# Issuing attention scores and the chunk-0 late-key products one step earlier on TensorE in the steady steps, with a new steady PSUM bank table and a moved state update on VectorE

A Trainium2 kernel in raw Bass, reviewed for correctness before it was run.

## The reference

~~~python
import numpy as np
import jax
import jax.numpy as jnp
def _softmax(x, axis=-1):
    return jax.nn.softmax(x, axis=axis)
def _gelu(x):
    return jax.nn.gelu(x, approximate=True)
def _silu(x):
    return jax.nn.silu(x)
def _sigmoid(x):
    return jax.nn.sigmoid(x)
def _layernorm(x, axis=-1, eps=1e-05):
    m = jnp.mean(x, axis=axis, keepdims=True)
    v = jnp.var(x, axis=axis, keepdims=True)
    return (x - m) / jnp.sqrt(v + eps)
def _scatter_add(tgt, idx, src, axis=0):
    return tgt.at[idx].add(src)
def _segment_sum(src, seg, n):
    return jax.ops.segment_sum(src, seg, n)
kernel_name = 'mk_seq_preln_d1_jaxref_r4_5ae320'
def setup_inputs(seed: int=0):
    np.random.seed(seed)
    _w = jnp.asarray
    def _L0_attn_setup():
        import jax, jax.numpy as jnp
        import numpy as np
        B, N, DIM, H, DH = (1, 512, 256, 16, 64)
        EPS = 0.001
        def _split_heads(t):
            b, n, _ = t.shape
            return t.reshape(b, n, H, DH).transpose(0, 2, 1, 3)
        key = jax.random.key(seed)
        ks = jax.random.split(key, 6)
        x = jax.random.normal(ks[0], (B, N, DIM), dtype=jnp.float32)
        scale = 1.0 / np.sqrt(DIM)
        Wq = jax.random.normal(ks[1], (DIM, H * DH), dtype=jnp.float32) * scale
        Wk = jax.random.normal(ks[2], (DIM, H * DH), dtype=jnp.float32) * scale
        Wv = jax.random.normal(ks[3], (DIM, H * DH), dtype=jnp.float32) * scale
        Wo = jax.random.normal(ks[4], (H * DH, DIM), dtype=jnp.float32) * (1.0 / np.sqrt(H * DH))
        bo = jax.random.normal(ks[5], (DIM,), dtype=jnp.float32) * 0.01
        return {'x': x, 'Wq': Wq, 'Wk': Wk, 'Wv': Wv, 'Wo': Wo, 'bo': bo}
    _L0_attn_in = _L0_attn_setup()
    def _L0_ffn_setup():
        import jax, jax.numpy as jnp
        import numpy as np
        BLOCK = 16
        _GRID = jnp.array([0.0, 0.5, 1.0, 1.5, 2.0, 3.0, 4.0, 6.0], dtype=jnp.float32)
        _MID = jnp.array([0.25, 0.75, 1.25, 1.75, 2.5, 3.5, 5.0], dtype=jnp.float32)
        def fp4_quant_dequant(x):
            shape = x.shape
            xb = x.reshape(shape[:-1] + (shape[-1] // BLOCK, BLOCK))
            scale = jnp.max(jnp.abs(xb), axis=-1, keepdims=True) / 6.0
            scale = jnp.maximum(scale, jnp.float32(1e-12))
            xn = xb / scale
            idx = jnp.searchsorted(_MID, jnp.abs(xn))
            q = _GRID[idx] * jnp.sign(xn) * scale
            return q.reshape(shape)
        def fp4_linear(x, w):
            xq = fp4_quant_dequant(x)
            wq = fp4_quant_dequant(w)
            return jnp.einsum('bsk,nk->bsn', xq, wq)
        key = jax.random.key(seed)
        k1, k2, k3, k4 = jax.random.split(key, 4)
        H, I = (256, 704)
        x = jax.random.normal(k1, (4, 1024, H), dtype=jnp.float32)
        w_gate = jax.random.normal(k2, (I, H), dtype=jnp.float32) * 0.02
        w_up = jax.random.normal(k3, (I, H), dtype=jnp.float32) * 0.02
        w_down = jax.random.normal(k4, (H, I), dtype=jnp.float32) * 0.02
        return {'x': x, 'w_gate': w_gate, 'w_up': w_up, 'w_down': w_down}
    _L0_ffn_in = _L0_ffn_setup()
    _d = {'L0_attn_x': _L0_attn_in['x'], 'L0_attn_Wq': _L0_attn_in['Wq'], 'L0_attn_Wk': _L0_attn_in['Wk'], 'L0_attn_Wv': _L0_attn_in['Wv'], 'L0_attn_Wo': _L0_attn_in['Wo'], 'L0_attn_bo': _L0_attn_in['bo'], 'L0_ffn_w_gate': _L0_ffn_in['w_gate'], 'L0_ffn_w_up': _L0_ffn_in['w_up'], 'L0_ffn_w_down': _L0_ffn_in['w_down']}
    _x0 = _d['L0_attn_x']
    _d['L0_attn_x'] = jax.random.normal(jax.random.fold_in(jax.random.key(seed), 1), (16, 512, 256), dtype=_x0.dtype)
    del _x0
    return _d
def reference(L0_attn_x, L0_attn_Wq, L0_attn_Wk, L0_attn_Wv, L0_attn_Wo, L0_attn_bo, L0_ffn_w_gate, L0_ffn_w_up, L0_ffn_w_down):
    def _L0_attn_ref(x, Wq, Wk, Wv, Wo, bo):
        import jax, jax.numpy as jnp
        import numpy as np
        B, N, DIM, H, DH = (1, 512, 256, 16, 64)
        EPS = 0.001
        def _split_heads(t):
            b, n, _ = t.shape
            return t.reshape(b, n, H, DH).transpose(0, 2, 1, 3)
        b, n, _ = x.shape
        q = _split_heads(x @ Wq)
        k = _split_heads(x @ Wk)
        v = _split_heads(x @ Wv)
        q = jax.nn.relu(q) + EPS
        k = jax.nn.relu(k) + EPS
        k_cumsum = jnp.cumsum(k, axis=2)
        context = jnp.cumsum(jnp.einsum('bhnd,bhne->bhnde', k, v), axis=2)
        D_inv = 1.0 / jnp.einsum('bhnd,bhnd->bhn', k_cumsum, q)
        attn = jnp.einsum('bhnd,bhnde,bhn->bhne', q, context, D_inv)
        attn = attn.transpose(0, 2, 1, 3).reshape(b, n, H * DH)
        return attn @ Wo + bo
    def _L0_ffn_ref(x, w_gate, w_up, w_down):
        import jax, jax.numpy as jnp
        import numpy as np
        BLOCK = 16
        _GRID = jnp.array([0.0, 0.5, 1.0, 1.5, 2.0, 3.0, 4.0, 6.0], dtype=jnp.float32)
        _MID = jnp.array([0.25, 0.75, 1.25, 1.75, 2.5, 3.5, 5.0], dtype=jnp.float32)
        def fp4_quant_dequant(x):
            shape = x.shape
            xb = x.reshape(shape[:-1] + (shape[-1] // BLOCK, BLOCK))
            scale = jnp.max(jnp.abs(xb), axis=-1, keepdims=True) / 6.0
            scale = jnp.maximum(scale, jnp.float32(1e-12))
            xn = xb / scale
            idx = jnp.searchsorted(_MID, jnp.abs(xn))
            q = _GRID[idx] * jnp.sign(xn) * scale
            return q.reshape(shape)
        def fp4_linear(x, w):
            xq = fp4_quant_dequant(x)
            wq = fp4_quant_dequant(w)
            return jnp.einsum('bsk,nk->bsn', xq, wq)
        gate = fp4_linear(x, w_gate)
        y = fp4_linear(x, w_up)
        h = jax.nn.silu(gate) * y
        return fp4_linear(h, w_down)
    x = L0_attn_x
    x = x + _L0_attn_ref(_layernorm(x, axis=-1), L0_attn_Wq, L0_attn_Wk, L0_attn_Wv, L0_attn_Wo, L0_attn_bo)
    x = x + _L0_ffn_ref(_layernorm(x, axis=-1), L0_ffn_w_gate, L0_ffn_w_up, L0_ffn_w_down)
    return x
_drawn_inputs = setup_inputs
def setup_inputs(seed=0):
    import zlib
    import numpy as np
    out = dict(_drawn_inputs(seed))
    spreads = {}
    factors = {'L0_attn_bo': 5.269}
    for name, (base, spread) in spreads.items():
        noise = np.random.default_rng([zlib.crc32(name.encode()), seed]).standard_normal(out[name].shape)
        drawn = base * np.exp(spread * noise) if base else spread * noise
        out[name] = jnp.asarray(drawn.astype(out[name].dtype))
    for name, factor in factors.items():
        out[name] = (out[name] * factor).astype(out[name].dtype)
    return out
~~~

## The kernel before

This version passed the check below.

Parts that the change does not touch are left out, as marked.

~~~python
from contextlib import ExitStack
import concourse.bass as bass
from concourse import mybir
ALU = mybir.AluOpType
ACT = mybir.ActivationFunctionType
AX = mybir.AxisListType
F32 = mybir.dt.float32
F32R = mybir.dt.float32r
I32 = mybir.dt.int32
BF16 = mybir.dt.bfloat16
P = 128
HALF = 2
FP4_BLOCK = 16
QK_EPS = 0.001
LN_EPS = 1e-5
SCALE_FLOOR = 1e-12
SQUARE_SCALE = 2.0 ** 11 / 6.0 ** 0.5
SQUARE_SHIFT = 341.0 * 2.0 ** 14
TIE_DOWN = 1.0 - 2.0 ** -22
class Banks:
    def __init__(self, table):
        self.table = table
# ... lines 23 to 36 left out
def build_program(nc, x, Wq, Wk, Wv, Wo, bo, w_gate, w_up, w_down, out):
    SEQS, N, DIM = x.shape
    INNER = Wq.shape[1]
    FFN = w_gate.shape[0]
    DH = 64
    HEADS = INNER // DH
    PAIRS = HEADS // 2
    CHUNKS = N // P
    UNITS = CHUNKS // HALF
    ALL_CHUNKS = SEQS * CHUNKS
    ALL_HALVES = SEQS * UNITS
    KD = DIM // P
    KI = INNER // P
    KF = -(-FFN // P)
    FPAD = KF * P
    FH = FFN // 2
    VW = DH + 1
    XB, HB = DIM // FP4_BLOCK, FFN // FP4_BLOCK
    PAD_BLOCKS = (FPAD - FFN) // FP4_BLOCK
    HALF_PAIRS = PAIRS // 2
    HALF_COLS = HALF_PAIRS * VW
    HQ_GROUPS = [(0, 4), (4, KF)]
    LAST_HQ_GROUPS = [(0, 2), (2, KF)]
    END = ALL_CHUNKS - 2
    LAST = ALL_CHUNKS - 1
    GROUP = 32
    GROUPS = P // GROUP
    SENT_HQ = range(1, END - 3)
    SENT_ATTN = range(CHUNKS, END)
    WARM = CHUNKS
    LATE_HQ = range(1, END - 4, 2)
# ... lines 68 to 70 left out
    with ExitStack() as ctx:
        def sb(name, shape, dt=F32):
            return ctx.enter_context(nc.sbuf_tensor(name, shape, dt))
        def sem(name):
            return ctx.enter_context(nc.semaphore(name))
# ... lines 76 to 105 left out
        attn_away = nc.dram_tensor("attn_away", (P, INNER), F32, kind="Internal").ap()
# ... lines 107 to 124 left out
        hq_away = nc.dram_tensor("hq_away", (P, FPAD), F32, kind="Internal").ap()
        hqT_hi, hqT_lo = sb("hqT_hi", [P, KF, P], F32R), sb("hqT_lo", [P, KF, P], F32R)
        out_sb = sb("out_sb", [P, 2, DIM])
        banks_all = ctx.enter_context(nc.psum_tensor("bank", [P, 8, 512], F32))
# ... lines 129 to 161 left out
        x_amax_ready, x_scale_ready, x_inv_ready, x_scaled_ready = (
            sem("x_amax_ready"), sem("x_scale_ready"), sem("x_inv_ready"), sem("x_scaled_ready"))
        x_square_ready, x_round, x_grid_ready, xq_ready = (
            sem("x_square_ready"), sem("x_round"), sem("x_grid_ready"), sem("xq_ready"))
        xq_turned, xqT_hi_ready, xqT_ready = sem("xq_turned"), sem("xqT_hi_ready"), sem("xqT_ready")
        gate_done, up_done = sem("gate_done"), sem("up_done")
        silu_ready, hid_ready = sem("silu_ready"), sem("hid_ready")
        h_amax_ready, h_scale_ready, h_inv_ready, h_scaled_ready = (
            sem("h_amax_ready"), sem("h_scale_ready"), sem("h_inv_ready"), sem("h_scaled_ready"))
        h_square_ready, h_round, h_grid_ready, hq_ready = (
            sem("h_square_ready"), sem("h_round"), sem("h_grid_ready"), sem("hq_ready"))
        hq_turned, hqT_hi_ready, hqT_ready = sem("hq_turned"), sem("hqT_hi_ready"), sem("hqT_ready")
        attn_copied, hq_copied = sem("attn_copied"), sem("hq_copied")
        attn_blocks_ready, attn_sent, attn_back = (
            sem("attn_blocks_ready"), sem("attn_sent"), sem("attn_back"))
        down_done, out_ready = sem("down_done"), sem("out_ready")
        hq_blocks_ready, hq_sent, hq_back = sem("hq_blocks_ready"), sem("hq_sent"), sem("hq_back")
        out_stored = sems("out_stored", 2)
        def place(g):
            if g < WARM:
                return f"warm{g}"
            return g % CHUNKS if g < END else g - END + CHUNKS
        def unit_place(u, t):
            return place(HALF * (u - 1) + t) if u else "first"
        def hq_groups(n):
            return LAST_HQ_GROUPS if n == LAST else HQ_GROUPS
        def side_by_side(name, g, n):
            k = bank_of[name, place(g), n]
            assert bank_of[name, place(g), n + 1] == k + 1
            return banks_all[:, k:k + 2, 0:HALF_COLS]
        def exists(n, count):
            return 0 <= n < count
        def run_steps(step, even_step=None, odd_step=None):
            for g in range(END):
                (step if g < WARM or not even_step else odd_step if g % 2 else even_step)(*divmod(g, CHUNKS))
        QK_ORDER = [0, 4, 2, 6, 1, 5, 3, 7]
        FIRST_QK_ORDER = [0, 2, 4, 6, 1, 3, 5, 7]
        def qk_tile(u, n):
            return (QK_ORDER if u else FIRST_QK_ORDER)[n]
        first = [("x", "first", 0)] + [("v", "first", n) for n in range(2 * HALF)]
        first += [("qk", "first", n) for n in range(PAIRS)]
        warm = {
            "x": [(0,), (), (4,), ()],
            "scores": [(1, 2), (5, 6), (5, 6), (2, 3, 4, 5)],
            "k": [(3, 4), (7, 0), (7, 0), ()],
            "xq": [(5,), (1,), (1,), (6,)],
            "v": [(6, 7), (2, 3), (2, 3), (7, 0)],
            "kv": [(0, 1), (4, 5), (4, 5), ()],
            "av": [(2, 3, 4, 5), (6, 7, 0, 1), (6, 7, 0, 1), (1, 2, 3, 4)],
            "wo": [(2,), (2,), (5,), (6,)],
            "gate_up": [(7, 0, 1, 2), (0, 1, 2, 3), (3, 4, 5, 6), (3, 4, 5, 6)],
            "late_kv": [(), (3, 4), (2, 3), (0, 1)],
            "qk": [(), (3, 4, 5, 6, 4, 5, 6, 7), (), (6, 7, 0, 1, 7, 0, 1, 2)],
            "down": [(7,), (0,), (2,), (3,)],
        }
        steady = {
            "x": [(0,), (), (7,), ()],
            "scores": [(5, 3), (3, 6), (6, 2), (2, 5, 7, 3)],
            "k": [(1, 6), (4, 7), (0, 1), ()],
            "xq": [(4,), (4,), (5,), (0,)],
            "v": [(2, 7), (5, 0), (7, 3), (6, 0)],
            "kv": [(0, 1), (3, 4), (4, 5), ()],
            "av": [(3, 4, 5, 6), (6, 7, 1, 2), (6, 7, 0, 1), (1, 2, 4, 5)],
            "gate_up": [(7, 4, 5, 0), (7, 3, 5, 2), (5, 3, 6, 4), (4, 5, 3, 7)],
            "late_kv": [(), (1, 2), (3, 4), (0, 1)],
            "qk": [(), (5, 0, 5, 6, 4, 6, 0, 1), (), (7, 3, 7, 1, 6, 1, 2, 4)],
            "wo": [(3,), (2,), (6,), (2,)],
            "down": [(1,), (5,), (2,), (7,)],
        }
        end = {
            "late_kv": [(0, 1), (6, 7)],
            "scores": [(4, 2), (4, 5, 7, 6)],
            "k": [(3, 5)],
            "xq": [(6,), (0,), (2,), (5,)],
            "kv": [(0, 1)],
            "av": [(4, 5, 2, 3), (2, 3, 5, 6)],
            "attn": [(3, 2), (6, 4)],
            "wo": [(1,), (3,)],
            "hq": [(6, 1), (7, 1), (3, 0), (2, 1), (2, 1)],
            "gate_up": [(7, 6, 1, 7), (1, 0, 7, 2), (4, 2, 6, 5), (3, 4, 5, 0)],
            "down": [(4,), (1,), (6,), (3,), (3,)],
        }
        end_banks = {(name, CHUNKS + k, n): at for name, steps in end.items()
                     for k, places in enumerate(steps) for n, at in enumerate(places)}
        steady_banks = {(name, c, n): at for name, steps in steady.items()
                        for c, places in enumerate(steps) for n, at in enumerate(places)}
        warm_banks = {(name, f"warm{g}", n): at for name, steps in warm.items()
                      for g, places in enumerate(steps) for n, at in enumerate(places)}
        bank_of = {**in_turn(first, 8), **warm_banks, **steady_banks, **end_banks}
        bank_of.update({(name, f"warm{g}", n): bank_of["av", f"warm{g}", n] for name in ("attn", "hq")
                        for g in range(WARM) for n in range(2)})
        def key_rows(pair, late):
            at = DH * ((pair >= PAIRS // 2) != late)
            return slice(at, at + DH)
        def query_rows(pair, late):
            at = DH * ((pair % 2 == 1) != late)
            return slice(at, at + DH)
        def probs_cols(pair, odd, late):
            at = 512 * odd + (2 * (pair % (PAIRS // 2)) + late) * DH
            return slice(at, at + DH)
        def early_cols(pair):
            at = pair % 2 * 3 * DH
            return slice(at, at + DH)
        def late_cols(pair):
            at = pair % 2 * 3 * DH + (1 + pair // (PAIRS // 2)) * DH
            return slice(at, at + DH)
        probs_tiles = [probs[:, 6 * DH * n:6 * DH * (n + 1)] for n in range(4)]
        last_probs_tiles = [t[:].rearrange("p h d -> p (h d)")[:, 0:6 * DH]
                            for t in (x_in[0], x_in[1], xn, x_bias[0])]
        state_mid = probs[:, 1024:1024 + PAIRS * VW].rearrange("p (n e) -> p n e", e=VW)
        def key_order(pair):
            return slice(DH, 3 * DH) if pair >= PAIRS // 2 else slice(0, P)
        def key_cols(t, pair, late):
            at = t * P + DH * ((pair >= PAIRS // 2) != late)
            return slice(at, at + DH)
        ffn_jobs = [(which, j, 2 * DIM) for which in ("gate", "up") for j in range(KF // 2)]
        GATE_UP_JOBS = len(ffn_jobs)
        ffn_jobs += [("down", r, FFN) for r in range(KD)]
        JOBS_AT = {(0, "begin"): (0,), (0, "attend"): (1,), (1, "scores"): (2,), (1, "attend"): (3,),
                   (1, "project"): (4,), (1, "out"): (5,), (2, "out"): (6,), (3, "project"): (7,)}
        def jobs_at(g, place):
            return JOBS_AT.get((g, place), ())
        def first_turn_of(job):
            return job if job < GATE_UP_JOBS else GATE_UP_JOBS + (job - GATE_UP_JOBS) * len(HQ_GROUPS)
        w_scales = [h_scale[:], w_scale[:, 0, :], w_scale[:, 1, :], w_scale[:, 2, :]]
        w_stage = [hid[:], h_scaled[:], silu[:].rearrange("p h f -> p (h f)")]
        W_BANKS = [("xq", "warm0", 0), ("gate_up", "warm0", 0), ("xq", "warm1", 0), ("hq", "warm1", 0), ("hq", "warm1", 0), ("hq", "warm1", 0),
                   ("hq", "warm2", 0), ("gate_up", "warm2", 0), ("hq", "warm3", 1), ("hq", "warm3", 0)]
        def ffn_turns(job):
            which, j, _ = job
# ... lines 292 to 312 left out
        POOL_HQ = range(END - 3, END)
        POOL_ATTN = (END,)
# ... lines 315 to 456 left out
        def _(pe):
# ... lines 458 to 492 left out
            def project_v(b, c, u, t):
                for n in range(2):
# ... lines 495 to 503 left out
                    product(dst, lambda kt: xT_lo[:, kt, t, at], lambda kt: wv_hi[:, kt, cols], KD, last=True
                            ).then_inc(v_projected, 1)
            def project_qk(b, c, u, n0, n1):
                pe.wait_ge(xT_ready, 2 * u + 2)
                for n in range(n0, n1):
                    k = banks.take(pe, ("qk", unit_place(u, 1), n), b, qk_relu,
                                   lambda b, n=n: PAIRS * (UNITS * b + c // 2 + 1) + n + 1 if c != "first" else n + 1)
                    for s in range(2):
# ... lines 512 to 518 left out
                    last.then_inc(qk_projected, 1)
            def scores(b, c, g, u):
                t = c % 2
                pe.wait_ge(qk_ready, PAIRS * u + 4)
                to = [banks.take(pe, ("scores", place(g), odd), b, probs_ready,
                                 lambda b, odd=odd: 4 * (CHUNKS * b + c) + 2 * odd + 2) for odd in range(2)]
                for j in range(HALF_PAIRS):
# ... lines 526 to 536 left out
                last.then_inc(scores_done, 4)
            def last_scores(b, c, g, u, parts=range(2)):
                t = c % 2
                for n in parts:
                    pe.wait_ge(qk_ready, PAIRS * u + 4 * (n + 1))
                    to = [banks.take(pe, ("scores", place(g), 2 * n + odd), b, probs_ready,
                                        lambda b, m=2 * n + odd: 4 * (CHUNKS * b + c) + m + 1) for odd in range(2)]
                    for j in (2 * n, 2 * n + 1):
# ... lines 545 to 568 left out
            def keys_by_values(c, kv, late):
# ... lines 570 to 578 left out
                return last
            def late_keys(b, c, g):
                kv = [banks.take(pe, ("late_kv", place(g), n), b, state_ready, lambda b: (CHUNKS - 1) * b + c)
                      for n in range(2)]
                keys_by_values(c - 1, kv, True).then_inc(kv_done, 1)
            def attend(b, c, g, u, between):
# ... lines 585 to 591 left out
                early_keys()
                to = [[banks.take(pe, ("av", place(g), 2 * half + odd), b, attn_ready,
                                  lambda b, half=half: 2 * (CHUNKS * b + c) + half + 1) for odd in range(2)]
                      for half in range(2)]
# ... lines 596 to 604 left out
                for first in (True, False):
                    for half in range(2):
                        if not first:
                            pe.wait_ge(late_keys_done, 2 * ((CHUNKS - 1) * b + c) + half + 1)
                        for pair in range(HALF_PAIRS * half, HALF_PAIRS * (half + 1)):
# ... lines 610 to 613 left out
                for late in (False, True):
                    if not late and c == 0:
                        continue
                    if late:
# ... lines 618 to 631 left out
            def last_attend(b, c, g, u):
# ... lines 633 to 635 left out
                tiles = last_probs_tiles if g == LAST else probs_tiles
                to = [[banks.take(pe, ("av", place(g), 2 * half + odd), b, attn_ready,
                                  lambda b, half=half: 2 * (CHUNKS * b + c) + half + 1) for odd in range(2)]
                      for half in range(2)]
# ... lines 640 to 681 left out
            def project_out(b, c, g):
                k = banks.take(pe, ("wo", place(g), 0), b, x2_ready, lambda b: CHUNKS * b + c + 1)
                dst = bank[k][:, 0:DIM]
                pe.wait_ge(attnT_hi_ready, 2 * (g + 1))
# ... lines 686 to 690 left out
            def turn_xq(b, c, g):
# ... lines 692 to 695 left out
                last.then_inc(xq_turned, 1)
            def gate_up(b, c, g, half):
                cols = slice(half * FH, (half + 1) * FH)
                pe.wait_ge(xqT_hi_ready, g + 1)
                for s, (w_hi, w_lo, done, used) in enumerate(((wg_hi, wg_lo, gate_done, silu_ready),
                                                              (wu_hi, wu_lo, up_done, hid_ready))):
                    k = banks.take(pe, ("gate_up", place(g + 2), 2 * half + s), b, used,
                                   lambda b: 2 * (CHUNKS * b + c - 2) + half + 1)
                    dst = bank[k][:, 0:FH]
                    product(dst, lambda kt: xqT_hi[:, kt, :], lambda kt: w_hi[:, kt, cols], KD, first=True)
                    product(dst, lambda kt: xqT_hi[:, kt, :], lambda kt: w_lo[:, kt, cols], KD)
                    pe.wait_ge(xqT_ready, g + 1)
                    product(dst, lambda kt: xqT_lo[:, kt, :], lambda kt: w_hi[:, kt, cols], KD, last=True
                            ).then_inc(done, 1)
            def turn_hq(b, c, g, n):
                pe.wait_ge(hq_ready, g + 1 + n * (g == LAST))
                if g in POOL_HQ:
                    k = banks.take(pe, ("hq", place(g + 3), n), b, hq_copied,
                                   lambda b: 2 * (CHUNKS * b + c - 3 - POOL_HQ[0]) + n + 1)
                else:
                    k = banks.take(pe, ("hq", place(g + 3), n), b, hqT_ready,
                                   lambda b: 2 * (CHUNKS * b + c - 3) + n + 1)
                k0, k1 = hq_groups(g)[n]
                for kt in range(k0, k1):
                    last = pe.transpose(turn[k][:, kt - k0, :], hq[:, kt * P:(kt + 1) * P], ident[:])
                last.then_inc(hq_turned, 1)
            def down(b, c, g, between=None):
                k = banks.take(pe, ("down", place(g + 3), 0), b, out_ready, lambda b: CHUNKS * b + c - 2)
                dst = bank[k][:, 0:DIM]
                pe.wait_ge(hqT_hi_ready, 2 * (g + 1))
                high, rest = hqT_of(g)
                product(dst, lambda kt: high[:, kt, :], lambda kt: wd_hi[:, kt, :], KF, first=True)
                product(dst, lambda kt: high[:, kt, :], lambda kt: wd_lo[:, kt, :], KF - 1)
                if between:
                    between()
                pe.wait_ge(hqT_ready, 2 * (g + 1))
                product(dst, lambda kt: rest[:, kt, :], lambda kt: wd_hi[:, kt, :], KF, last=True
                        ).then_inc(down_done, 1)
            def idle_products(n, cols):
                for _ in range(n):
                    pe.matmul(bank[bank_of["qk", "first", 2]][:, 0:cols], state_flat[:, 0:P], state_flat[:, 0:cols],
                              start=True, stop=True)
            pe.wait_ge(state_cleared, 1)
            idle_products(3, 512)
            pe.wait_ge(constants_ready, 6)
            turn_x(0, "first", 0)
            idle_products(2, 256)
            project_first_v()
            pe.wait_ge(attn_w_ready, 3)
            project_qk(0, "first", 0, 0, 2)
            pe.wait_ge(attn_w_ready, 4)
            project_qk(0, "first", 0, 2, PAIRS)
            def turn_weights(jobs):
                for job in jobs:
                    pe.wait_ge(ffn_w_quantized, job + 1)
                    for m, (blocks, *_) in enumerate(ffn_turns(ffn_jobs[job])):
                        m += first_turn_of(job)
                        k = banks.take(pe, W_BANKS[m], 0, ffn_w_ready, lambda b, m=m: m + 1)
                        for col, place in blocks:
                            last = pe.transpose(turn[k][:, place, :], hq[:, col:col + P], ident[:])
                        last.then_inc(ffn_w_turned, 1)
            def step(b, c):
                g, u = CHUNKS * b + c, UNITS * b + c // 2
                gated, downed = exists(g - 2, ALL_CHUNKS), exists(g - 3, ALL_CHUNKS)
                project = c % 2 == 1
                def between():
                    if project:
                        project_qk(b, c, u + 1, 0, 1)
                turned_late = g >= WARM and c % 2 == 1
                if c % 2 == 0 and g <= WARM:
                    turn_x(b, c, u + 1)
                turn_weights(jobs_at(g, "begin"))
                if c:
                    late_keys(b, c, g)
                if c < CHUNKS - 1:
                    scores(b, c, g, u)
                    turn_k(b, c, g)
                else:
                    last_scores(b, c, g, u)
                turn_weights(jobs_at(g, "scores"))
                if gated and not turned_late:
                    turn_xq(b, c, g - 2)
                project_v(b, c, u + 1, c % 2)
                if c < CHUNKS - 1:
                    attend(b, c, g, u, between)
                else:
                    last_attend(b, c, g, u)
                if is_late(g - 1) and c % 2 == 0:
                    project_out(*divmod(g - 1, CHUNKS), g - 1)
                turn_weights(jobs_at(g, "attend"))
                if g == 2:
                    pe.wait_ge(ffn_w_ready, first_turn_of(GATE_UP_JOBS))
                for n in range(2):
                    if project:
                        project_qk(b, c, u + 1, 2 * n + (c == 1 and n == 0), 2 * n + 2)
                    if turned_late and n == 0:
                        if is_late(g - 1):
                            project_out(*divmod(g - 1, CHUNKS), g - 1)
                        turn_xq(b, c, g - 2)
                turn_weights(jobs_at(g, "project"))
                if down_step(g - 4) == g:
                    down(*divmod(g - 1, CHUNKS), g - 4)
                for n in range(2):
                    if gated:
                        gate_up(b, c, g - 2, n)
                    if g not in SENT_ATTN:
                        turn_attn(b, c, g, n)
                if project:
                    project_qk(b, c, u + 1, 4, 6)
                    if g == 3:
                        for m in range(2):
                            turn_hq(b, c, 0, m)
                    project_qk(b, c, u + 1, 6, PAIRS)
                if g == 3:
                    pe.wait_ge(ffn_w_ready, first_turn_of(len(ffn_jobs)))
                    pe.wait_ge(down_w_stacked, KD)
                if project and WARM < g < END - 1:
                    turn_x(*divmod(g + 1, CHUNKS), u + 2)
                if downed and down_step(g - 3) == g:
                    down(b, c, g - 3)
                turn_weights(jobs_at(g, "out"))
                if g == 0:
                    pe.wait_ge(wo_w_ready, 2)
                if not is_late(g):
                    project_out(b, c, g)
                turn_weights(jobs_at(g, "end"))
            run_steps(step)
            def step_of(n):
                return divmod(n, CHUNKS)
            def end_xq(n):
                turn_xq(*step_of(n + 2), n)
            def end_gate_up(n, half):
                gate_up(*step_of(n + 2), n, half)
            def end_hq(n, half):
                turn_hq(*step_of(n + 3), n, half)
            def end_down(n, between=None):
                down(*step_of(n + 3), n, between)
            FILL_BANK = 7
            def fill(n):
                banks.clear(pe, FILL_BANK)
                for _ in range(n):
                    pe.matmul(bank[FILL_BANK][:, 0:DIM], wo_hi[:, 0, 0:P], wo_hi[:, 1, :], start=True, stop=True)
            def end_turn_attn(n):
                for half in range(2):
                    turn_attn(*step_of(n), n, half)
            before, last = END, LAST
            u = before // HALF
            def beside_attention():
                late_keys(*step_of(last), last)
                end_gate_up(before - 2, 1)
            end_xq(before - 2)
            scores(*step_of(before), before, u)
            late_keys(*step_of(before), before)
            turn_k(*step_of(before), before)
            end_gate_up(before - 2, 0)
# ... lines 851 to 853 left out
            end_hq(before - 3, 1)
            last_scores(*step_of(last), last, u, (0,))
            end_turn_attn(before)
            last_scores(*step_of(last), last, u, (1,))
            end_down(before - 3)
            project_out(*step_of(before), before)
# ... lines 860 to 886 left out
        def _(act):
# ... lines 888 to 895 left out
            def relu_qk(c, u, n):
                m = qk_tile(u, n)
                act.wait_ge(qk_projected, PAIRS * u + n + 1)
                act.activation(flat(qkT[:, 2 * m:2 * m + 2, :]), bank[bank_of["qk", unit_place(u, 1), n]][:], ACT.Relu
                               ).then_inc(qk_relu, 1)
            def high_x(c, u):
# ... lines 902 to 995 left out
            def silu_of(n, half):
                act.wait_ge(gate_done, 2 * n + half + 1)
                if n:
                    act.wait_ge(hid_ready, 2 * (n - 1) + half + 1)
                act.activation(silu[:, half, :], bank[bank_of["gate_up", place(n + 2), 2 * half]][:, 0:FH],
                               ACT.Silu).then_inc(silu_ready, 1)
            def square_h(n):
# ... lines 1003 to 1010 left out
            def step(b, c):
                g, u = CHUNKS * b + c, UNITS * b + c // 2
                normed = exists(g - 1, ALL_CHUNKS)
                gated, downed = exists(g - 2, ALL_CHUNKS), exists(g - 3, ALL_CHUNKS)
                project = c % 2 == 1
                if c % 2 == 0:
                    high_x(c, u + 1)
                high_ffn_weights(jobs_at(g, "begin"))
                if c < CHUNKS - 1:
                    for n in range(2):
                        keys_to_tokens(b, c, n)
                high_ffn_weights(jobs_at(g, "scores"))
                if gated:
                    high_xq(g - 2)
# ... lines 1025 to 1036 left out
                for n in range(2):
                    if project:
                        if c == 1 and n == 0:
                            act.wait_ge(av_done, 2 * (g + 1))
                        relu_qk(c, u + 1, 2 * n)
                        relu_qk(c, u + 1, 2 * n + 1)
                if g == 3:
                    square_h(0)
                high_ffn_weights(jobs_at(g, "project"))
                if g == 2:
                    act.wait_ge(ffn_w_quantized, 6)
# ... lines 1048 to 1056 left out
                if g == 1:
                    square_weights(5)
                if project:
                    for n in range(4, PAIRS):
                        relu_qk(c, u + 1, n)
# ... lines 1062 to 1071 left out
            def even_step(b, c):
                g, u = CHUNKS * b + c, UNITS * b + c // 2
                high_x(c, u + 1)
                if g - 1 in SENT_ATTN:
                    high_sent_attn(g - 1)
                if g > WARM:
                    square_h(g - 3)
                for n in range(2):
                    keys_to_tokens(b, c, n)
                high_xq(g - 2)
                evacuate_v(c, u + 1, 0, 1 - c // 2)
                if not is_late(g - 1):
                    normalize_x2(g - 1)
                    square_x(g - 1)
# ... lines 1086 to 1175 left out
        def _(pool):
# ... lines 1177 to 1299 left out
            def step(b, c):
                g, u = CHUNKS * b + c, UNITS * b + c // 2
                project = c % 2 == 1
                if g == 0:
                    scale_weights((1,))
# ... lines 1305 to 1319 left out
                if g == 0:
                    scale_weights((2,))
                if project:
                    for n in range(4):
                        add_eps(u + 1, n)
# ... lines 1325 to 1328 left out
                if c % 2 == 1 and exists(u + 2, ALL_HALVES):
                    rstd_1(u + 2)
                if project:
                    for n in range(6, PAIRS):
                        add_eps(u + 1, n)
# ... lines 1334 to 1390 left out
        def _(dve):
# ... lines 1392 to 1506 left out
            def mask(g, n):
                b, c = divmod(g, CHUNKS)
                got = bank[bank_of["scores", place(g), n]]
                if n == 0 and g - 1 in SENT_ATTN:
                    dve.wait_ge(attn_sent, 48 * sent_attn(g))
# ... lines 1512 to 1527 left out
            def add_early(g):
# ... lines 1529 to 1534 left out
                else:
                    dve.tensor_tensor(mid, held, got, ALU.add).then_inc(state_mid_ready, 1)
            def add_late(g):
                b, c = divmod(g, CHUNKS)
                got = side_by_side("late_kv", g, 0)
                held, mid = (t.rearrange("p (n j) e -> p n (j e)", n=2) for t in (state[:], state_mid))
                dve.wait_ge(state_mid_ready, (CHUNKS - 1) * b + c)
                dve.wait_ge(kv_done, (CHUNKS - 1) * b + c)
                dve.tensor_tensor(held, mid, got, ALU.add).then_inc(state_ready, 1)
            def normalize(g, half):
                got = side_by_side("av", g, 2 * half).rearrange("p o (j e) -> p o j e", e=VW)
                inv = inv_den[:, 8 * half:8 * half + 8].rearrange("p (o j a) -> p o j a", o=2, a=1)
                to = attn[:, half * 512:(half + 1) * 512].rearrange("p (j o e) -> p o j e", o=2, e=DH)
# ... lines 1548 to 1562 left out
            def add_x(g):
                b, c = divmod(g, CHUNKS)
                dve.wait_ge(wo_done, g + 1)
                dve.wait_ge(x_bias_ready, g // HALF + 1)
                dve.tensor_tensor(x2_of(g), bank[bank_of["wo", place(g), 0]][:, 0:DIM], x_bias[c // 2][:, c % 2, :],
                                  ALU.add).then_inc(x2_ready, 1)
                dve.wait_ge(x2_ready, g + 1)
# ... lines 1570 to 1589 left out
            def gated_by_silu(g, half):
# ... lines 1591 to 1594 left out
                dve.tensor_tensor(hid[:, half * FH:(half + 1) * FH], silu[:, half, :],
                                  bank[bank_of["gate_up", place(g + 2), 2 * half + 1]][:, 0:FH],
                                  ALU.mult).then_inc(hid_ready, 1)
            def begin_h(g):
# ... lines 1599 to 1634 left out
            def step(b, c):
# ... lines 1636 to 1644 left out
                if c:
                    add_late(g)
                mask(g, 0)
                if normed:
                    variance(g - 1)
                for n in range(1, 2 if c < CHUNKS - 1 else 4):
                    mask(g, n)
                low_ffn_weights(jobs_at(g, "scores"))
                if is_step(0):
                    low_wo(0)
# ... lines 1655 to 1672 left out
                if normed and g > 2:
                    end_x(g - 1)
                if not is_step(3):
                    normalize(g, 0)
                    normalize(g, 1)
# ... lines 1678 to 1683 left out
                    end_x(0)
                    quantize_begin(5)
                if is_step(2):
                    quantize_end(6)
                    begin_x(1)
                if is_step(3):
                    dve.wait_ge(ffn_w_quantized, len(ffn_jobs))
                    begin_h(0)
                    low_ffn_weights(jobs_at(3, "project"))
                    round_h(0)
                if not is_step(3):
                    low_ffn_weights(jobs_at(g, "project"))
                for half in range(2):
                    if gated:
                        gated_by_silu(g - 2, half)
                    low_attn(g, half)
                if is_step(3):
                    for n in range(2):
                        low_hq(0, n)
                if is_step(0):
                    low_ffn_weights(jobs_at(g, "attend"))
                    quantize_end(2)
                    quantize_begin(3)
                if is_step(1):
                    quantize_end(5)
                if is_step(2):
                    end_x(1)
                if norm:
                    ln1_begin(u + 2, par)
                    dve.wait_ge(ln1_stats, u + 3)
                if norm:
                    ln1_var_of(u + 2)
                if is_step(3):
                    begin_h(1)
                low_ffn_weights(jobs_at(g, "out"))
                if downed:
                    residual(g - 3)
                add_x(g)
                if is_step(0):
                    quantize_end(3)
            def even_step(b, c):
                g, u = CHUNKS * b + c, UNITS * b + c // 2
                low_x(c, u + 1)
                if c:
                    add_late(g)
                mask(g, 0)
                mask(g, 1)
                if not is_late(g - 1):
                    variance(g - 1)
                low_xq(g - 2)
                round_h(g - 3)
                add_early(g)
                if not is_late(g - 1):
                    begin_x(g - 1)
                normalize(g, 0)
                normalize(g, 1)
                block_attn(g)
                if not is_late(g - 1):
                    end_x(g - 1)
                block_hq(g - 3)
                if is_late(g - 1):
                    add_x(g - 1)
                    variance(g - 1)
                gated_by_silu(g - 2, 0)
                gated_by_silu(g - 2, 1)
            def odd_step(b, c):
                g, u = CHUNKS * b + c, UNITS * b + c // 2
                add_late(g)
                for n in range(2 if c < CHUNKS - 1 else 4):
                    mask(g, n)
                if is_late(g - 2):
                    begin_x(g - 2)
                begin_h(g - 3)
                if c < CHUNKS - 1:
                    add_early(g)
                if is_late(g - 2):
                    end_x(g - 2)
                round_h(g - 3)
                normalize(g, 0)
                normalize(g, 1)
                add_x(g - 1)
                variance(g - 1)
                low_xq(g - 2)
                block_hq(g - 3)
                block_attn(g)
                begin_x(g - 1)
                residual(g - 4)
                if exists(u + 2, ALL_HALVES):
                    ln1_begin(u + 2, c // 2)
                    dve.wait_ge(ln1_stats, u + 3)
                    ln1_var_of(u + 2)
                end_x(g - 1)
                gated_by_silu(g - 2, 0)
                gated_by_silu(g - 2, 1)
                begin_h(g - 2)
                if g == END - 1:
                    round_h(g - 2)
                residual(g - 3)
                if not is_late(g):
                    add_x(g)
            run_steps(step, even_step, odd_step)
            before, last = END, LAST
            low_xq(before - 2)
            variance(before - 1)
            add_late(before)
            mask(before, 0)
            mask(before, 1)
            begin_x(before - 1)
            gated_by_silu(before - 2, 0)
            add_early(before)
            add_late(last)
            end_x(before - 1)
            normalize(before, 0)
            normalize(before, 1)
            gated_by_silu(before - 2, 1)
            dve.wait_ge(x_bias_ready, ALL_HALVES)
            dve.wait_ge(xT_turned, ALL_HALVES)
            mask(last, 0)
            begin_h(before - 2)
            mask(last, 1)
            mask(last, 2)
            mask(last, 3)
            round_h(before - 2)
            residual(before - 3)
            add_x(before)
# ... lines 1809 to 1844 left out
_INS = ["L0_attn_x", "L0_attn_Wq", "L0_attn_Wk", "L0_attn_Wv", "L0_attn_Wo", "L0_attn_bo",
        "L0_ffn_w_gate", "L0_ffn_w_up", "L0_ffn_w_down"]
def kernel(**inputs):
# ... lines 1848 to 1853 left out
    for name in _INS:
        a = _np.ascontiguousarray(inputs[name])
        arrays[f"in_{name}"] = a
        args.append(nc.dram_tensor(f"in_{name}", a.shape, _mybir.dt.from_np(a.dtype), kind="ExternalInput").ap())
    args.append(nc.dram_tensor("out", inputs["L0_attn_x"].shape, _mybir.dt.float32, kind="ExternalOutput").ap())
# ... lines 1859 to 1862 left out
~~~

## The change

In the steady steps, TensorE issues the scores of the following odd chunk inside the current even chunk's `attend`, through `between`: all of them after chunk 0, and the first part of `last_scores` after chunk 2. The late-key products for chunk 1 also move to the end of chunk 0's attention, and VectorE's matching `add_late` moves into the same step. VectorE should then find its scores waiting when an odd step begins, and TensorE should have work while it waits on the state. The `steady` bank table is rearranged so that the scores issued early keep their banks across the step boundary.

~~~diff
--- before.py
+++ after.py
@@ -215,18 +215,18 @@
             "down": [(7,), (0,), (2,), (3,)],
         }
         steady = {
             "x": [(0,), (), (7,), ()],
-            "scores": [(5, 3), (3, 6), (6, 2), (2, 5, 7, 3)],
-            "k": [(1, 6), (4, 7), (0, 1), ()],
+            "scores": [(5, 3), (2, 7), (6, 2), (2, 3, 5, 6)],
+            "k": [(1, 6), (3, 4), (0, 1), ()],
             "xq": [(4,), (4,), (5,), (0,)],
-            "v": [(2, 7), (5, 0), (7, 3), (6, 0)],
+            "v": [(2, 7), (6, 5), (7, 3), (4, 7)],
             "kv": [(0, 1), (3, 4), (4, 5), ()],
-            "av": [(3, 4, 5, 6), (6, 7, 1, 2), (6, 7, 0, 1), (1, 2, 4, 5)],
-            "gate_up": [(7, 4, 5, 0), (7, 3, 5, 2), (5, 3, 6, 4), (4, 5, 3, 7)],
-            "late_kv": [(), (1, 2), (3, 4), (0, 1)],
-            "qk": [(), (5, 0, 5, 6, 4, 6, 0, 1), (), (7, 3, 7, 1, 6, 1, 2, 4)],
-            "wo": [(3,), (2,), (6,), (2,)],
+            "av": [(3, 4, 5, 6), (6, 7, 1, 2), (6, 7, 0, 1), (0, 1, 2, 3)],
+            "gate_up": [(4, 5, 6, 0), (7, 3, 5, 2), (5, 6, 7, 4), (4, 5, 3, 7)],
+            "late_kv": [(), (0, 1), (3, 4), (0, 1)],
+            "qk": [(), (5, 0, 5, 6, 4, 6, 0, 1), (), (7, 5, 7, 6, 4, 1, 2, 6)],
+            "wo": [(3,), (2,), (4,), (2,)],
             "down": [(1,), (5,), (2,), (7,)],
         }
         end = {
             "late_kv": [(0, 1), (6, 7)],
@@ -757,38 +757,47 @@
             def step(b, c):
                 g, u = CHUNKS * b + c, UNITS * b + c // 2
                 gated, downed = exists(g - 2, ALL_CHUNKS), exists(g - 3, ALL_CHUNKS)
                 project = c % 2 == 1
+                steady = g >= WARM
                 def between():
-                    if project:
+                    if steady:
+                        if c == 0:
+                            scores(b, c + 1, g + 1, u)
+                        elif c == 2:
+                            last_scores(b, c + 1, g + 1, u, (0,))
+                    elif project:
                         project_qk(b, c, u + 1, 0, 1)
-                turned_late = g >= WARM and c % 2 == 1
+                turned_late = steady and c % 2 == 1
                 if c % 2 == 0 and g <= WARM:
                     turn_x(b, c, u + 1)
                 turn_weights(jobs_at(g, "begin"))
-                if c:
+                if c and not (steady and c == 1):
                     late_keys(b, c, g)
                 if c < CHUNKS - 1:
-                    scores(b, c, g, u)
+                    if not (steady and c == 1):
+                        scores(b, c, g, u)
                     turn_k(b, c, g)
                 else:
-                    last_scores(b, c, g, u)
+                    last_scores(b, c, g, u, (1,) if steady else range(2))
                 turn_weights(jobs_at(g, "scores"))
                 if gated and not turned_late:
                     turn_xq(b, c, g - 2)
                 project_v(b, c, u + 1, c % 2)
                 if c < CHUNKS - 1:
                     attend(b, c, g, u, between)
                 else:
                     last_attend(b, c, g, u)
+                if steady and c == 0:
+                    late_keys(b, c + 1, g + 1)
                 if is_late(g - 1) and c % 2 == 0:
                     project_out(*divmod(g - 1, CHUNKS), g - 1)
                 turn_weights(jobs_at(g, "attend"))
                 if g == 2:
                     pe.wait_ge(ffn_w_ready, first_turn_of(GATE_UP_JOBS))
                 for n in range(2):
                     if project:
-                        project_qk(b, c, u + 1, 2 * n + (c == 1 and n == 0), 2 * n + 2)
+                        project_qk(b, c, u + 1, 2 * n + (c == 1 and n == 0 and not steady), 2 * n + 2)
                     if turned_late and n == 0:
                         if is_late(g - 1):
                             project_out(*divmod(g - 1, CHUNKS), g - 1)
                         turn_xq(b, c, g - 2)
@@ -1737,8 +1746,10 @@
                     begin_x(g - 1)
                 normalize(g, 0)
                 normalize(g, 1)
                 block_attn(g)
+                if c == 0:
+                    add_late(g + 1)
                 if not is_late(g - 1):
                     end_x(g - 1)
                 block_hq(g - 3)
                 if is_late(g - 1):
@@ -1747,9 +1758,10 @@
                 gated_by_silu(g - 2, 0)
                 gated_by_silu(g - 2, 1)
             def odd_step(b, c):
                 g, u = CHUNKS * b + c, UNITS * b + c // 2
-                add_late(g)
+                if c > 1:
+                    add_late(g)
                 for n in range(2 if c < CHUNKS - 1 else 4):
                     mask(g, n)
                 if is_late(g - 2):
                     begin_x(g - 2)
~~~

## The check

The check is the build for the chip, then a run in the instruction-level simulator with its race detector on. The run must end, and the outputs must be finite and agree with the reference within bounds. The ways it can end:

A. it passes
B. a data race: two accesses to the same memory (SBUF, PSUM or DRAM) that nothing orders, a PSUM bank conflict among them
C. a semaphore race: a wait that different increments can meet, or an increment or clear that is not ordered with a wait and can change what the wait sees
D. deadlock or hang: instructions wait on each other for ever, whether the build finds the cycle, the simulator stops, or the run times out
E. NaN or inf turns up in an output or on the way
F. wrong values: finite, but they differ from the reference by more than the check allows
G. a read of memory that was never written or still holds another tile's data, or an access out of bounds
H. the build refuses the kernel: no space, an operand or instruction that the hardware rules do not allow, or a check of the builder such as low-precision accumulation
I. the chip stops the program with an error

## The review, before the run

`banks.take` is only partly visible. Its arguments are a key, a semaphore and a count, so it evidently makes TensorE wait until the bank's previous holder is released. A bad table entry can therefore show up as a wait that cannot end, not as overwritten data.

**Safe: state.** `add_late(g + 1)` at c == 0 waits for `state_mid_ready` and `kv_done` at 3b+1. `add_early(g)` and the moved `late_keys(b, c + 1, g + 1)` both supply these within step g. It runs after both `normalize` calls, so TensorE's reads in `attend(g)` are over. The masks of chunk 1 write `probs` columns 0 to 1023, and `state_mid` starts at 1024.

**Safe: counts.** Each score, late-key product and qk tile is still issued once and in order. With `between` no longer projecting in steady steps, `not steady` makes the qk loop start at 0. `last_scores` already accepted parts. The loop ends at g = 61, so no early scores cross into the tail.

**Safe: qkT.** Chunks 0 and 1 share u, and so do chunks 2 and 3. The visible relu wait on `av_done` comes after both chunks' reads.

**Safe: adjacency.** The new `av` (0,1,2,3) and `late_kv` (0,1) satisfy `side_by_side`.

**Banks held across the boundary.** Scores for g+1 issued in step g are released only by `mask(g + 1, ·)`, in VectorE's next step. No TensorE work that VectorE still needs in step g may retake those banks.
- After chunk 0 the held banks are 2 and 7. `late_kv` (0,1) and `gate_up` (4,5,6,0) avoid them.
- After chunk 2 the held banks are 2 and 3. `gate_up` (5,6,7,4) avoids them.
- The remaining taker is `wo`. Even steps contain `if is_late(g - 1) and c % 2 == 0: project_out(...)`, after `attend`. It uses `("wo", place(g - 1), 0)`. In step c=2 that is `wo[1]` = 2, and in step c=0 it is `wo[3]` = 2. Both are held.

**Is an odd chunk late?** The body of `is_late` is not shown, but its uses say yes.
- `even_step` has a branch `if is_late(g - 1):` with `add_x(g - 1)`.
- `odd_step` quantizes g-2 under `is_late(g - 2)`, and it places `low_xq(g - 2)` after that.
- ScalarE runs `high_sent_attn(g - 1)` in the even step.
- Chunk 3 is not late, because it belongs to the warm steps. Chunk 61 is not late either, because the tail begins with its variance. Chunks 5, 7, … are late.
- Even chunks are late too. Otherwise `wo[2]` = 4 would collide with `v` (4,7).

**Worked at g = 6 (b=1, c=2).**
1. `between` runs `last_scores(1, 3, 7, 3, (0,))`. Bank 2 is recorded as free at `probs_ready` ≥ 4·7+0+1 = 29.
2. `project_out(1, 1, 5)` takes bank 2, so TensorE waits for 29.
3. VectorE in step 6 has done `mask(6,0)` and `mask(6,1)`, so `probs_ready` is 28. It reaches `add_x(5)` and waits for `wo_done` ≥ 6, which only that `project_out` gives.
4. `mask(7,0)`, the increment to 29, is in `odd_step(7)`, behind `add_x(5)`.

TensorE and VectorE wait on each other for ever. Step 8 has the same cycle: `scores(9)` holds bank 2 until 38, and `project_out(7)` wants bank 2. In the version before, the next chunk's scores were not yet issued at that point. Bank 2 then held scores of the current chunk or evacuated values, so `wo` = 2 was sound.

**Steps 4 and 5.** No earlier failure appears. `between` at g=4 takes banks 2 and 7 from `v`, which ScalarE evacuates in that step. `late_kv` takes 0 and 1 after `add_early`. Chunk 3 is not late, so there is no `project_out(3)`. In step 5, `wo[0]` = 3 follows `kv` (3,4), freed by `add_early(5)`.

**Numerics, shapes and dtypes** are untouched. Only issue order and bank numbers changed.

Least trusted place: the unchanged odd entries of `"wo": [(3,), (2,), (4,), (2,)]` beside `"scores"` (2,7) and (2,3,5,6). The remaining doubt is the hidden body of `is_late`.

A 13%, B 3%, C 2%, D 78%, E 0.5%, F 2%, G 0.5%, H 0.5%, I 0.5%

Forecast: D.

## The result

The version deadlocked.

~~~text
DeadlockException: Deadlock detected!
simulate(): machine quiescent with 5 timeline(s) still parked — deadlock:
  core 0 I-149: parked on SemWait { wait: SyncWait { sync_type: semaphore, id: 201, ant_name: Some("hq_blocks_ready"), wait_mode: sem_ge_imm, wait_value: Some(4), wait_reg: None }, receive_overhead_ns: 0 }
  core 0 I-21138: parked on SemWait { wait: SyncWait { sync_type: semaphore, id: 179, ant_name: Some("gate_done"), wait_mode: sem_ge_imm, wait_value: Some(9), wait_reg: None }, receive_overhead_ns: 4 }
  core 0 I-23656: parked on SemWait { wait: SyncWait { sync_type: semaphore, id: 164, ant_name: Some("ln2_var"), wait_mode: sem_ge_imm, wait_value: Some(6), wait_reg: None }, receive_overhead_ns: 8 }
  core 0 I-25888: parked on SemWait { wait: SyncWait { sync_type: semaphore, id: 160, ant_name: Some("wo_done"), wait_mode: sem_ge_imm, wait_value: Some(6), wait_reg: None }, receive_overhead_ns: 11 }
  core 0 I-3453: parked on SemWait { wait: SyncWait { sync_type: semaphore, id: 145, ant_name: Some("probs_ready"), wait_mode: sem_ge_imm, wait_value: Some(29), wait_reg: None }, receive_overhead_ns: 12 }
  Core 0: PE waits for DVE, DVE waits for PE.
  Core 0: PE is stuck at I-3453 (EventSemaphore, just before kernel.py:461): probs_ready (Sem145) is 28 and must be >= 29. DVE I-25909 (TensorTensor, kernel.py:1533) would add 1, but comes 14 instructions after I-25888, where DVE is stuck; 143 more instructions would add to it.
  Core 0: DVE is stuck at I-25888 (EventSemaphore, just before kernel.py:1576): wo_done (Sem160) is 5 and must be >= 6. PE I-3478 (Matmult, kernel.py:461) would add 1, but comes 24 instructions after I-3453, where PE is stuck; 58 more instructions would add to it.
  Core 0: ACT is stuck at I-21138 (EventSemaphore, just before kernel.py:1009): gate_done (Sem179) is 8 and must be >= 9. PE I-3487 (Matmult, kernel.py:461) would add 1, but comes 31 instructions after I-3453, where PE is stuck; 119 more instructions would add to it.
  Core 0: PL is stuck at I-23656 (EventSemaphore, just before kernel.py:1277): ln2_var (Sem164) is 5 and must be >= 6. DVE I-25897 (TensorScalarPtr, kernel.py:1587) would add 1, but comes 6 instructions after I-25888, where DVE is stuck; 58 more instructions would add to it.
  Core 0: SP is stuck at I-149 (EventSemaphore, just before kernel.py:404): hq_blocks_ready (Sem201) is 3 and must be >= 4. DVE I-25967 (StreamTranspose, kernel.py:1619) would add 1, but comes 47 instructions after I-25888, where DVE is stuck; 54 more instructions would add to it.
~~~

## The repair

A later version passed the same check. Against the failing version:

~~~diff
--- before.py
+++ after.py
@@ -219,19 +219,19 @@
             "scores": [(5, 3), (2, 7), (6, 2), (2, 3, 5, 6)],
             "k": [(1, 6), (3, 4), (0, 1), ()],
             "xq": [(4,), (4,), (5,), (0,)],
             "v": [(2, 7), (6, 5), (7, 3), (4, 7)],
             "kv": [(0, 1), (3, 4), (4, 5), ()],
             "av": [(3, 4, 5, 6), (6, 7, 1, 2), (6, 7, 0, 1), (0, 1, 2, 3)],
             "gate_up": [(4, 5, 6, 0), (7, 3, 5, 2), (5, 6, 7, 4), (4, 5, 3, 7)],
             "late_kv": [(), (0, 1), (3, 4), (0, 1)],
             "qk": [(), (5, 0, 5, 6, 4, 6, 0, 1), (), (7, 5, 7, 6, 4, 1, 2, 6)],
-            "wo": [(3,), (2,), (4,), (2,)],
+            "wo": [(3,), (4,), (6,), (3,)],
             "down": [(1,), (5,), (2,), (7,)],
         }
         end = {
             "late_kv": [(0, 1), (6, 7)],
             "scores": [(4, 2), (4, 5, 7, 6)],
             "k": [(3, 5)],
             "xq": [(6,), (0,), (2,), (5,)],
             "kv": [(0, 1)],
             "av": [(4, 5, 2, 3), (2, 3, 5, 6)],
~~~

## Why

**The fault.** The change issues part of the next chunk's scores early, and one of the banks they hold is the bank that the following `project_out` takes. The lines are `last_scores(b, c + 1, g + 1, u, (0,))` in `between`, the new entry `(2, 3, 5, 6)` in `"scores"`, and the `"wo"` entry for place 1. That entry stayed at 2.

**TensorE's order in step 6** (b=1, c=2):
1. `attend(b, c, g, u, between)` runs `last_scores` for chunk 7, part 0. It takes banks 2 and 3.
2. `project_out(*divmod(g - 1, CHUNKS), g - 1)` for chunk 5 takes `wo` at place 1, which is bank 2.
3. `gate_up(b, c, g - 2, n)` comes later.

The score tile in bank 2 is released at `4 * (CHUNKS * b + c) + m + 1`. With b=1, c=3 and m=0 that is 29, the value in the message. The masks of chunks 0 to 6 give 7·4 = 28, the value found.

**VectorE's order:** `mask(6, 0)` and `mask(6, 1)`, then `add_x(5)` near the end of `even_step`, then `mask(7, 0)` in `odd_step(7)`. `add_x(5)` waits for `wo_done` at `g + 1` = 6, and the message finds 5.

On VectorE the parked wait at I-25888 comes 14 instructions before I-25909, which would raise `probs_ready`. On TensorE the parked wait at I-3453 comes 24 instructions before the Matmult that would raise `wo_done`. Each engine waits for an increment that lies behind the other's wait.

The other three parked engines follow from this:
- ScalarE wants `gate_done` 9, which is `2 * n + half + 1` for chunk 4. That comes from the `gate_up` behind the blocked `project_out`.
- The message places the `ln2_var` increment that GPSIMD needs behind VectorE's parked wait.
- It places the `hq_blocks_ready` increment that SyncE needs there too.

**The repair** changes one line: `"wo": [(3,), (4,), (6,), (3,)]`.
- Place 1 moves from 2 to 4. Bank 4 was last held by `kv` of chunk 6, which `add_early(6)` releases before `add_x(5)` in the same `even_step`. This removes the printed cycle.
- Place 3 moves from 2 to 3. By the code, step 8 would close the same cycle: `scores(9)` holds banks 2 and 7 until `mask(9, ·)`, and `project_out(7)` would ask for bank 2. Bank 3 was held by `av` of chunk 8, which `normalize(8, 0)` releases before `add_x(7)`. That second cycle was not run, because the machine stopped at step 6.
- Place 2 moves from 4 to 6. It is used for even chunks, in odd steps, where `between` issues nothing early. It has no part in the printed cycle, and whether it was needed is not settled. Changing only places 1 and 3 was not run.

The repair cures the fault and hides nothing. The bank waits stay as they were, and the wanted bank now has a previous reader that runs before VectorE needs the result.

The moved `late_keys`, the moved `add_late` and the new `k`, `v`, `av`, `gate_up`, `late_kv` and `qk` entries are identical in the passing version. They are not the cause.

**Not settled:** the bodies of `banks.take` and `is_late` are left out. The value 29 and the wait for `wo_done` 6 fit a bank wait in a `project_out(5)` issued in step 6.

## On a chip

A chip would hang too, since both waits are semaphore waits in the program and neither engine can reach the instruction that would satisfy the other. This rests on the code and on the Trainium skill's page "Debugging Trainium Hangs", which names an unsatisfiable set of semaphore waits as a cause of kernel hangs. By the same page the run would end in an execution timeout, reported as `NRT_TIMEOUT` or as status 1204.

## The review in hindsight

The review was right in the letter and in the cycle. The deciding step was its rule "No TensorE work that VectorE still needs in step g may retake those banks", followed by checking each later taker against the held banks. Its worked case at g = 6 gives the 29, the 28 and the `wo_done` ≥ 6 that the tool printed.

One step was weak. "Even chunks are late too. Otherwise `wo[2]` = 4 would collide with `v` (4,7)" assumes that the new table is sound, which was the thing under examination. Better evidence stood in the code. In odd steady steps TensorE has `if is_late(g - 1): project_out(...)` with g-1 even, and `odd_step` on VectorE calls `add_x(g - 1)` for that even chunk. The forecast did not depend on this step.

## What to carry to other kernels

When work is issued a step early, list the PSUM banks it now holds across the step boundary and the instruction that releases each. Then check every later taker of those banks up to that release, including takers whose table rows the change left alone. If a taker waits for the release, and the releasing engine needs that taker's result before it reaches the release, the two engines deadlock. Put the numbers of the release count into one concrete trip: here 29 against 28 showed it.
